# Load semaphores for the two feed-forward biases and the residual reload in the FFN phase

A Trainium2 kernel in raw Bass, reviewed for correctness before it was run.

## The reference

~~~python
import numpy as np
import jax
import jax.numpy as jnp
def _softmax(x, axis=-1):
    return jax.nn.softmax(x, axis=axis)
def _gelu(x):
    return jax.nn.gelu(x, approximate=True)
def _silu(x):
    return jax.nn.silu(x)
def _sigmoid(x):
    return jax.nn.sigmoid(x)
def _layernorm(x, axis=-1, eps=1e-05):
    m = jnp.mean(x, axis=axis, keepdims=True)
    v = jnp.var(x, axis=axis, keepdims=True)
    return (x - m) / jnp.sqrt(v + eps)
def _scatter_add(tgt, idx, src, axis=0):
    return tgt.at[idx].add(src)
def _segment_sum(src, seg, n):
    return jax.ops.segment_sum(src, seg, n)
kernel_name = 'mk_seq_preln_d1_jaxref_r8_6539bb'
def setup_inputs(seed: int=0):
    np.random.seed(seed)
    _w = jnp.asarray
    def _L0_attn_setup():
        import jax, jax.numpy as jnp
        import numpy as np
        D_MODEL = 128
        H = 32
        P = 64
        N = 64
        G = 8
        K = 4
        D_INNER = H * P
        CONV_DIM = D_INNER + 2 * G * N
        D_PROJ = 2 * D_INNER + 2 * G * N + H
        GROUP_SIZE = D_INNER // G
        EPS = 1e-05
        def _rmsnorm(x, w):
            var = jnp.mean(jnp.square(x), axis=-1, keepdims=True)
            return x * jax.lax.rsqrt(var + EPS) * w
        def _silu(x):
            return x * jax.nn.sigmoid(x)
        def _mamba_layer(hidden_states, norm_w, in_proj_w, conv_w, conv_b, dt_bias, A_log, D, gate_norm_w, out_proj_w):
            B_, S, _ = hidden_states.shape
            residual = hidden_states
            x = _rmsnorm(hidden_states, norm_w)
            proj = jnp.einsum('bsd,de->bse', x, in_proj_w)
            z = proj[..., :D_INNER]
            xBC = proj[..., D_INNER:D_INNER + CONV_DIM]
            dt_raw = proj[..., D_INNER + CONV_DIM:]
            xc = jnp.swapaxes(xBC, 1, 2)
            xc = jnp.pad(xc, ((0, 0), (0, 0), (K - 1, 0)))
            xc = jax.lax.conv_general_dilated(xc, conv_w[:, None, :], window_strides=(1,), padding='VALID', dimension_numbers=('NCH', 'OIH', 'NCH'), feature_group_count=CONV_DIM)
            xc = xc + conv_b[None, :, None]
            xBC = _silu(jnp.swapaxes(xc, 1, 2))
            xs = xBC[..., :D_INNER].reshape(B_, S, H, P)
            Bg = xBC[..., D_INNER:D_INNER + G * N].reshape(B_, S, G, N)
            Cg = xBC[..., D_INNER + G * N:].reshape(B_, S, G, N)
            Bh = jnp.repeat(Bg, H // G, axis=2)
            Ch = jnp.repeat(Cg, H // G, axis=2)
            dt = jax.nn.softplus(dt_raw + dt_bias)
            A = -jnp.exp(A_log)
            dA = jnp.exp(dt * A)
            def step(h, inp):
                x_t, B_t, C_t, dA_t, dt_t = inp
                h = dA_t[..., None, None] * h + (dt_t[..., None] * x_t)[..., None] * B_t[:, :, None, :]
                y_t = jnp.einsum('bhpn,bhn->bhp', h, C_t)
                return (h, y_t)
            h0 = jnp.zeros((B_, H, P, N), hidden_states.dtype)
            tm = lambda a: jnp.swapaxes(a, 0, 1)
            _, y = jax.lax.scan(step, h0, (tm(xs), tm(Bh), tm(Ch), tm(dA), tm(dt)))
            y = jnp.swapaxes(y, 0, 1)
            y = y + D[None, None, :, None] * xs
            y = y.reshape(B_, S, D_INNER)
            g = y * _silu(z)
            gg = g.reshape(B_, S, G, GROUP_SIZE)
            var = jnp.mean(jnp.square(gg), axis=-1, keepdims=True)
            g = (gg * jax.lax.rsqrt(var + EPS)).reshape(B_, S, D_INNER) * gate_norm_w
            out = jnp.einsum('bsd,de->bse', g, out_proj_w)
            return residual + out
        key = jax.random.key(seed)
        ks = jax.random.split(key, 6)
        B_, S = (1, 256)
        sc = lambda k, shape, s=0.02: jax.random.normal(k, shape, jnp.float32) * s
        return {'hidden_states': jax.random.normal(ks[0], (B_, S, D_MODEL), jnp.float32), 'norm_w': jnp.ones((D_MODEL,), jnp.float32), 'in_proj_w': sc(ks[1], (D_MODEL, D_PROJ)), 'conv_w': sc(ks[2], (CONV_DIM, K), 0.1), 'conv_b': jnp.zeros((CONV_DIM,), jnp.float32), 'dt_bias': sc(ks[3], (H,), 0.5), 'A_log': jnp.log(jnp.arange(1, H + 1, dtype=jnp.float32)), 'D': jnp.ones((H,), jnp.float32), 'gate_norm_w': jnp.ones((D_INNER,), jnp.float32), 'out_proj_w': sc(ks[4], (D_INNER, D_MODEL))}
    _L0_attn_in = _L0_attn_setup()
    def _L0_ffn_setup():
        import jax, jax.numpy as jnp
        import numpy as np
        LN_EPS = 1e-05
        def layer_norm(x, g, b):
            mu = jnp.mean(x, axis=-1, keepdims=True)
            var = jnp.mean(jnp.square(x - mu), axis=-1, keepdims=True)
            return (x - mu) * jax.lax.rsqrt(var + LN_EPS) * g + b
        def ternary_quant(w):
            scale = 1.0 / jnp.clip(jnp.mean(jnp.abs(w)), 1e-05)
            wq = jnp.clip(jnp.round(w * scale), -1.0, 1.0) / scale
            return w + jax.lax.stop_gradient(wq - w)
        key = jax.random.key(seed)
        ks = jax.random.split(key, 3)
        dim, hidden = (128, 512)
        B, S = (8, 128)
        x = jax.random.normal(ks[0], (B, S, dim), dtype=jnp.float32)
        w1 = jax.random.normal(ks[1], (hidden, dim), dtype=jnp.float32) * 0.02
        w2 = jax.random.normal(ks[2], (dim, hidden), dtype=jnp.float32) * 0.02
        return {'x': x, 'ln1_g': jnp.ones((dim,), jnp.float32), 'ln1_b': jnp.zeros((dim,), jnp.float32), 'w1': w1, 'b1': jnp.zeros((hidden,), jnp.float32), 'ln2_g': jnp.ones((hidden,), jnp.float32), 'ln2_b': jnp.zeros((hidden,), jnp.float32), 'w2': w2, 'b2': jnp.zeros((dim,), jnp.float32)}
    _L0_ffn_in = _L0_ffn_setup()
    _d = {'L0_attn_hidden_states': _L0_attn_in['hidden_states'], 'L0_attn_norm_w': _L0_attn_in['norm_w'], 'L0_attn_in_proj_w': _L0_attn_in['in_proj_w'], 'L0_attn_conv_w': _L0_attn_in['conv_w'], 'L0_attn_conv_b': _L0_attn_in['conv_b'], 'L0_attn_dt_bias': _L0_attn_in['dt_bias'], 'L0_attn_A_log': _L0_attn_in['A_log'], 'L0_attn_D': _L0_attn_in['D'], 'L0_attn_gate_norm_w': _L0_attn_in['gate_norm_w'], 'L0_attn_out_proj_w': _L0_attn_in['out_proj_w'], 'L0_ffn_ln1_g': _L0_ffn_in['ln1_g'], 'L0_ffn_ln1_b': _L0_ffn_in['ln1_b'], 'L0_ffn_w1': _L0_ffn_in['w1'], 'L0_ffn_b1': _L0_ffn_in['b1'], 'L0_ffn_ln2_g': _L0_ffn_in['ln2_g'], 'L0_ffn_ln2_b': _L0_ffn_in['ln2_b'], 'L0_ffn_w2': _L0_ffn_in['w2'], 'L0_ffn_b2': _L0_ffn_in['b2']}
    _x0 = _d['L0_attn_hidden_states']
    _d['L0_attn_hidden_states'] = jax.random.normal(jax.random.fold_in(jax.random.key(seed), 1), (8, 512, 128), dtype=_x0.dtype)
    del _x0
    return _d
def reference(L0_attn_hidden_states, L0_attn_norm_w, L0_attn_in_proj_w, L0_attn_conv_w, L0_attn_conv_b, L0_attn_dt_bias, L0_attn_A_log, L0_attn_D, L0_attn_gate_norm_w, L0_attn_out_proj_w, L0_ffn_ln1_g, L0_ffn_ln1_b, L0_ffn_w1, L0_ffn_b1, L0_ffn_ln2_g, L0_ffn_ln2_b, L0_ffn_w2, L0_ffn_b2):
    def _L0_attn_ref(hidden_states, norm_w, in_proj_w, conv_w, conv_b, dt_bias, A_log, D, gate_norm_w, out_proj_w):
        import jax, jax.numpy as jnp
        import numpy as np
        D_MODEL = 128
        H = 32
        P = 64
        N = 64
        G = 8
        K = 4
        D_INNER = H * P
        CONV_DIM = D_INNER + 2 * G * N
        D_PROJ = 2 * D_INNER + 2 * G * N + H
        GROUP_SIZE = D_INNER // G
        EPS = 1e-05
        def _rmsnorm(x, w):
            var = jnp.mean(jnp.square(x), axis=-1, keepdims=True)
            return x * jax.lax.rsqrt(var + EPS) * w
        def _silu(x):
            return x * jax.nn.sigmoid(x)
        def _mamba_layer(hidden_states, norm_w, in_proj_w, conv_w, conv_b, dt_bias, A_log, D, gate_norm_w, out_proj_w):
            B_, S, _ = hidden_states.shape
            residual = hidden_states
            x = _rmsnorm(hidden_states, norm_w)
            proj = jnp.einsum('bsd,de->bse', x, in_proj_w)
            z = proj[..., :D_INNER]
            xBC = proj[..., D_INNER:D_INNER + CONV_DIM]
            dt_raw = proj[..., D_INNER + CONV_DIM:]
            xc = jnp.swapaxes(xBC, 1, 2)
            xc = jnp.pad(xc, ((0, 0), (0, 0), (K - 1, 0)))
            xc = jax.lax.conv_general_dilated(xc, conv_w[:, None, :], window_strides=(1,), padding='VALID', dimension_numbers=('NCH', 'OIH', 'NCH'), feature_group_count=CONV_DIM)
            xc = xc + conv_b[None, :, None]
            xBC = _silu(jnp.swapaxes(xc, 1, 2))
            xs = xBC[..., :D_INNER].reshape(B_, S, H, P)
            Bg = xBC[..., D_INNER:D_INNER + G * N].reshape(B_, S, G, N)
            Cg = xBC[..., D_INNER + G * N:].reshape(B_, S, G, N)
            Bh = jnp.repeat(Bg, H // G, axis=2)
            Ch = jnp.repeat(Cg, H // G, axis=2)
            dt = jax.nn.softplus(dt_raw + dt_bias)
            A = -jnp.exp(A_log)
            dA = jnp.exp(dt * A)
            def step(h, inp):
                x_t, B_t, C_t, dA_t, dt_t = inp
                h = dA_t[..., None, None] * h + (dt_t[..., None] * x_t)[..., None] * B_t[:, :, None, :]
                y_t = jnp.einsum('bhpn,bhn->bhp', h, C_t)
                return (h, y_t)
            h0 = jnp.zeros((B_, H, P, N), hidden_states.dtype)
            tm = lambda a: jnp.swapaxes(a, 0, 1)
            _, y = jax.lax.scan(step, h0, (tm(xs), tm(Bh), tm(Ch), tm(dA), tm(dt)))
            y = jnp.swapaxes(y, 0, 1)
            y = y + D[None, None, :, None] * xs
            y = y.reshape(B_, S, D_INNER)
            g = y * _silu(z)
            gg = g.reshape(B_, S, G, GROUP_SIZE)
            var = jnp.mean(jnp.square(gg), axis=-1, keepdims=True)
            g = (gg * jax.lax.rsqrt(var + EPS)).reshape(B_, S, D_INNER) * gate_norm_w
            out = jnp.einsum('bsd,de->bse', g, out_proj_w)
            return residual + out
        return _mamba_layer(hidden_states, norm_w, in_proj_w, conv_w, conv_b, dt_bias, A_log, D, gate_norm_w, out_proj_w)
    def _L0_ffn_ref(x, ln1_g, ln1_b, w1, b1, ln2_g, ln2_b, w2, b2):
        import jax, jax.numpy as jnp
        import numpy as np
        LN_EPS = 1e-05
        def layer_norm(x, g, b):
            mu = jnp.mean(x, axis=-1, keepdims=True)
            var = jnp.mean(jnp.square(x - mu), axis=-1, keepdims=True)
            return (x - mu) * jax.lax.rsqrt(var + LN_EPS) * g + b
        def ternary_quant(w):
            scale = 1.0 / jnp.clip(jnp.mean(jnp.abs(w)), 1e-05)
            wq = jnp.clip(jnp.round(w * scale), -1.0, 1.0) / scale
            return w + jax.lax.stop_gradient(wq - w)
        h = layer_norm(x, ln1_g, ln1_b)
        h = jnp.einsum('bsd,hd->bsh', h, ternary_quant(w1)) + b1
        h = jax.nn.gelu(h, approximate=False)
        h = layer_norm(h, ln2_g, ln2_b)
        out = jnp.einsum('bsh,dh->bsd', h, ternary_quant(w2)) + b2
        return out
    x = L0_attn_hidden_states
    x = x + _L0_attn_ref(_layernorm(x, axis=-1), L0_attn_norm_w, L0_attn_in_proj_w, L0_attn_conv_w, L0_attn_conv_b, L0_attn_dt_bias, L0_attn_A_log, L0_attn_D, L0_attn_gate_norm_w, L0_attn_out_proj_w)
    x = x + _L0_ffn_ref(_layernorm(x, axis=-1), L0_ffn_ln1_g, L0_ffn_ln1_b, L0_ffn_w1, L0_ffn_b1, L0_ffn_ln2_g, L0_ffn_ln2_b, L0_ffn_w2, L0_ffn_b2)
    return x
_drawn_inputs = setup_inputs
def setup_inputs(seed=0):
    import zlib
    import numpy as np
    out = dict(_drawn_inputs(seed))
    spreads = {'L0_attn_norm_w': (1.0, 0.2),
     'L0_attn_conv_b': (0.0, 0.1),
     'L0_attn_D': (1.0, 0.2),
     'L0_attn_gate_norm_w': (1.0, 0.2),
     'L0_ffn_ln1_g': (1.0, 0.6),
     'L0_ffn_ln1_b': (0.0, 0.647),
     'L0_ffn_b1': (0.0, 0.1),
     'L0_ffn_ln2_g': (1.0, 0.563),
     'L0_ffn_ln2_b': (0.0, 0.606),
     'L0_ffn_b2': (0.0, 0.1)}
    factors = {'L0_attn_dt_bias': 28.228, 'L0_attn_A_log': 64.0}
    for name, (base, spread) in spreads.items():
        noise = np.random.default_rng([zlib.crc32(name.encode()), seed]).standard_normal(out[name].shape)
        drawn = base * np.exp(spread * noise) if base else spread * noise
        out[name] = jnp.asarray(drawn.astype(out[name].dtype))
    for name, factor in factors.items():
        out[name] = (out[name] * factor).astype(out[name].dtype)
    return out
~~~

## The kernel before

This version failed with a semaphore race:

~~~text
SemaphoreRace: DVE (I-5349) waits for semaphore $211 b_load >= 16, which can be met by SP (I-179) (incremented it to 16) and also by SP (I-183) (incremented it to 48): on hardware the wait may pass after either.
~~~

Parts that the change does not touch are left out, as marked.

~~~python
from contextlib import ExitStack
import numpy as np
import concourse.bass as bass
from concourse import mybir
F32 = mybir.dt.float32
F32R = mybir.dt.float32r
BF16 = mybir.dt.bfloat16
ALU = mybir.AluOpType
ACT = mybir.ActivationFunctionType
AX_X = mybir.AxisListType.X
P = 128
NB, S, DM = 8, 512, 128
H, HP, G, NS, KW = 32, 64, 8, 64, 4
DI = H * HP
CH = S // P
NCH = NB * CH
UNITS, R = G // 2, 4
SLOTS = UNITS * R
TILES = 10
CONVS = 6
HID = 512
HT = HID // P
EPS = 1e-5
MAGIC = 1.5 * 2.0 ** 23
Z0, X0, B0, C0, DT0 = 0, DI, 2 * DI, 2 * DI + G * NS, 2 * DI + 2 * G * NS
DPROJ = DT0 + H
PLAN = [[2], [3, 4], [0, 1], [5]]
CONV_ORDER = [(q, t) for q in range(UNITS) for r in range(R) for t in PLAN[r]]
NCONV = len(CONV_ORDER)
# ... lines 30 to 38 left out
TAP = tap_numbers()
NTAP = len(TAP)
LAG_SSD, LAG_M, LAG_STATE, LAG_Y, LAG_SUM, LAG_VAR, LAG_FACTOR, LAG_NORM, LAG_OUT = 4, 5, 6, 7, 8, 12, 13, 14, 15
QUANT_SLOT = 7
XN_SLOT = 7
XO_SLOT = LAG_OUT
# ... lines 45 to 71 left out
MISC = misc_plan()
PR_ORDER = [(0, 0), (0, 1), (1, 0), (0, 2), (1, 1), (0, 3), (1, 2), (1, 3)]
PIECE = NB * S // 4
ROOT_STEPS = (2, 10)
DT_STEPS = 16
def pr_rest_of(part, piece):
    return PR_ORDER.index((part, piece)) + 1
PROJ = [(4 * q + r, t) for q in range(UNITS) for r in range(R) for t in PLAN[r] + ["z"]]
assert len(PROJ) % 2 == 0
FIRST_BANKS = (0, 4, 1, 5, 6, 7)
# ... lines 82 to 87 left out
def build(nc, hid_in, norm_w, in_w, conv_w, conv_b, dt_bias, a_log, d_skip, gnorm_w, out_w,
          ln1_g, ln1_b, w1, b1, ln2_g, ln2_b, w2, b2, out):
    ctx = ExitStack()
    with ctx:
        def sb(name, shape, dt=F32):
            return ctx.enter_context(nc.sbuf_tensor(name, shape, dt))
        def pb(name, shape, dt=F32):
            return ctx.enter_context(nc.psum_tensor(name, shape, dt))
        def sem(name):
            return ctx.enter_context(nc.semaphore(name))
# ... lines 98 to 116 left out
        aexp = sb("aexp", [P, 2, H])
        w1t = sb("w1t", [P, HID])
        w2t = sb("w2t", [P, HID])
        fg1 = sb("fg1", [P, 1])
        fb1 = sb("fb1", [P, 1])
# ... lines 122 to 126 left out
        xn_dram = nc.dram_tensor("xn_scratch", (P, NCH, DM), F32, kind="Internal").ap()
        res_dram = nc.dram_tensor("residual_scratch", (P, NCH, DM), F32, kind="Internal").ap()
        x1_dram = nc.dram_tensor("x1_scratch", (P, NCH, DM), F32, kind="Internal").ap()
# ... lines 130 to 231 left out
        tap = sem("tap")
        silu_done = sem("silu_done")
        gate_done = sem("gate_done")
        cb_ready = sem("cb_ready")
        cb_copied = sem("cb_copied")
        bt_ready = sem("bt_ready")
        bt_copied = sem("bt_copied")
        xt_ready = sem("xt_ready")
        xdt_done = sem("xdt_done")
        xw_done = sem("xw_done")
        bc_ready = sem("bc_ready")
        scanned = sem("scanned")
        cdec_done = sem("cdec_done")
        pend_done = sem("pend_done")
        m_done = sem("m_done")
        s_ready = sem("s_ready")
        hstep = sem("hstep")
        hbd_done = sem("hbd_done")
        y_ready = sem("y_ready")
        skipped = sem("skipped")
        gated_done = sem("gated_done")
        sq_done = sem("sq_done")
        ssum_step = sem("ssum_step")
        var_ready = sem("var_ready")
        var_copied = sem("var_copied")
        rstd_done = sem("rstd_done")
        rexp_done = sem("rexp_done")
        rbc_ready = sem("rbc_ready")
        rbc_copied = sem("rbc_copied")
        normed = sem("normed")
        out_copied = sem("out_copied")
        xo_ready = sem("xo_ready")
        x1_done = sem("x1_done")
        pr_scan = sem("pr_scan")
        dt_aux = sem("dt_aux")
        out_step = sem("out_step")
        f_loaded = [sem("f_loaded_even"), sem("f_loaded_odd")]
        f_xstats = sem("f_xstats")
        f_xaggr = sem("f_xaggr")
        f_xeps = sem("f_xeps")
        f_xr = sem("f_xr")
        f_xn = sem("f_xn")
        f_xb = sem("f_xb")
        f_t = sem("f_t")
        f_tcopy = sem("f_tcopy")
        f_mm1 = sem("f_mm1")
        f_h = sem("f_h")
        f_gelu = sem("f_gelu")
        f_hstats = sem("f_hstats")
        f_haggr = sem("f_haggr")
        f_heps = sem("f_heps")
        f_hr = sem("f_hr")
        f_nrm = sem("f_nrm")
        f_nt = sem("f_nt")
        f_ntcopy = sem("f_ntcopy")
        f_mm2 = sem("f_mm2")
        f_out = sem("f_out")
        f_stored = sem("f_stored")
        b_load = sem("b_load")
        q_load = sem("q_load")
        q_ones = sem("q_ones")
        q_abs = sem("q_abs")
        q_tot = sem("q_tot")
        q_step = sem("q_step")
        q_t = sem("q_t")
        q_copied = sem("q_copied")
        def after(eng, s, per, b, i):
            if isinstance(b, int) and b * per + i + 1 <= 0:
                return
            eng.wait_ge(s, b * per + (i + 1))
        def raw_t(i):
            return work[:, 1024 * i:1024 * i + 1024].rearrange("p (c d) -> p c d", d=DM)
        qw, qt = conv[:, 0:2, :], conv[:, 2:4, :]
        ones = xn_stage[:, 0, :]
        qs = xn_stage[:, 1, :]
        fx = cbs[:, :, :].rearrange("p a (c d) -> p a c d", d=DM)
        fres = gflat.rearrange("p (c d) -> p c d", d=DM)
        fxn = xdt[:, 0, :].rearrange("p (c d) -> p c d", d=DM)
        fxt = xdt[:, 1, :]
        bias1 = xdt[:, 2, :]
        bias2 = xdt[:, 3, 0:DM]
        fh = gate[:, :, :]
        fge = lm[:, :, :, :].rearrange("p (k a) b s -> p k (a b) s", k=2)
        fnt = cdec[:, :, :]
        fst = sq[:, :]
        bn_x = fst[:, 0:6 * CH].rearrange("p (c k) -> p c k", k=6)
        mv_x = fst[:, 32:32 + 2 * CH].rearrange("p (c k) -> p c k", k=2)
        ve_x, r_x = fst[:, 48:48 + CH], fst[:, 64:64 + CH]
        bn_h = fst[:, 128:128 + 6 * CH].rearrange("p (c k) -> p c k", k=6)
        mv_h = fst[:, 160:160 + 2 * CH].rearrange("p (c k) -> p c k", k=2)
        ve_h, r_h = fst[:, 176:176 + CH], fst[:, 192:192 + CH]
        h_bank = (bank[1], bank[2], bank[6], bank[7])
        def ffn_steps(step, loop):
            for i in range(-1, 2):
                step(i, i % 2, i // 2)
            with loop(1, NB // 2 - 1) as k:
                step(k * 2, 0, k)
                step(k * 2 + 1, 1, k)
            for i in range(NB - 2, NB + 2):
                step(i, i % 2, i // 2)
        def there(i, shift):
            return not isinstance(i, int) or 0 <= i + shift < NB
        def reach(eng, s, value, per, more=0):
            if isinstance(value, int) and value * per + more <= 0:
                return
            eng.wait_ge(s, value * per + more)
        def tile_sources(q):
            found = []
            bsrc = raw_w2[:, P * q:P * q + P]
            csrc = raw_w2[:, G * NS + P * q:G * NS + P * q + P]
            found.append((0, (bsrc, lambda w: w[:, q, 0, :])))
            found.append((1, (csrc, lambda w: w[:, q, 1, :])))
            for t0, at in ((2, X0), (CONVS, Z0)):
                src = raw_w[:, at + 512 * q:at + 512 * q + 512].rearrange("p (a r d) -> p r a d", a=2, r=R)
                found.append((t0, (src, lambda w, t0=t0: w[:, q, t0:t0 + R, :].rearrange("p r (a d) -> p r a d", a=2))))
            return found
        NSMALL = 2 + 2 * UNITS * 4 + 4 + 4
# ... lines 349 to 354 left out
        def _(sp):
# ... lines 356 to 362 left out
            with nc.allow_non_contiguous_dma(reason="small parameters"):
                sp.dma_start(dtb[:, :], dt_bias.rearrange("(o h) -> o h", o=1).broadcast_to([P, H])).then_inc(small_loaded, 16)
                sp.dma_start(alog[:, :], a_log.rearrange("(o h) -> o h", o=1).broadcast_to([P, H])).then_inc(small_loaded, 16)
                for a in range(2):
                    half = slice(HP * a, HP * a + HP)
                    for q in range(UNITS):
                        sp.dma_start(cw[half, q, 2:CONVS, :],
                                     conv_w[0:DI].rearrange("(q a r p) k -> q a p r k", q=UNITS, a=2, r=R)[q, a]).then_inc(small_loaded, 16)
                        sp.dma_start(cb_bias[half, q, 2:CONVS],
                                     conv_b[0:DI].rearrange("(q a r p) -> q a p r", q=UNITS, a=2, r=R)[q, a]).then_inc(small_loaded, 16)
                        sp.dma_start(gnw[half, R * q:R * q + R],
                                     gnorm_w.rearrange("(q a r p) -> q a p r", q=UNITS, a=2, r=R)[q, a]).then_inc(small_loaded, 16)
                        sp.dma_start(dskip[half, R * q:R * q + R],
                                     d_skip.rearrange("(q a r) -> q a r", q=UNITS, a=2)[q, a:a + 1].broadcast_to([HP, R])).then_inc(small_loaded, 16)
                for t, at in ((0, DI), (1, DI + G * NS)):
                    sp.dma_start(cw[:, :, t, :], conv_w[at:at + G * NS].rearrange("(q p) k -> p q k", p=P)).then_inc(small_loaded, 16)
                    sp.dma_start(cb_bias[:, :, t], conv_b[at:at + G * NS].rearrange("(q p) -> p q", p=P)).then_inc(small_loaded, 16)
                sp.dma_start(fg1[:, :], ln1_g.rearrange("(p o) -> p o", o=1)).then_inc(small_loaded, 16)
                sp.dma_start(fb1[:, :], ln1_b.rearrange("(p o) -> p o", o=1)).then_inc(small_loaded, 16)
                sp.dma_start(fg2[:, :], ln2_g.rearrange("(t p) -> p t", p=P)).then_inc(small_loaded, 16)
                sp.dma_start(fb2[:, :], ln2_b.rearrange("(t p) -> p t", p=P)).then_inc(small_loaded, 16)
            for a in range(2):
                src = out_w.rearrange("(q a r p) d -> a p q r d", q=UNITS, a=2, r=R)[a]
                for q in range(UNITS):
                    sp.dma_start(w_out[HP * a:HP * a + HP, R * q:R * q + R, :], src[:, q]).then_inc(wo_loaded, 16)
            for i in range(4):
                sp.wait_ge(xn_done, i + 1)
                sp.dma_start(xn_dram[:, 8 * i:8 * i + 8, :], raw_t(i)).then_inc(xn_stored, 16)
            for i in range(4):
                sp.wait_ge(resid, i + 1)
                sp.dma_start(res_dram[:, 8 * i:8 * i + 8, :], xg[i]).then_inc(res_stored, 16)
            sp.wait_ge(res_stored, 64)
            sp.wait_ge(xn_stored, 64)
            def batch(b):
                if following(b) is not None:
                    sp.wait_ge(xnt_ready, b + 1)
                    sp.dma_start(xn_stage[:, :, :], xn_dram[:, bass.ds((b + 1) * CH, CH), :]).then_inc(staged, 16)
                if not (isinstance(b, int) and b == 0):
                    sp.wait_ge(x1_done, b)
                    sp.dma_start(x1_dram[:, bass.ds((b - 1) * CH, CH), :], r_stage[:, :, :]).then_inc(x1_stored, 16)
                    sp.wait_ge(x1_stored, b * 16)
                if not (isinstance(b, int) and b == NB):
                    sp.dma_start(r_stage[:, :, :], res_dram[:, bass.ds(b * CH, CH), :]).then_inc(res_loaded, 16)
            batch(0)
            with sp.Fori(1, NB - 1) as b:
                batch(b)
            batch(NB - 1)
            sp.wait_ge(silu_done, NB * NCONV)
            sp.dma_start(qw[:, 0, :].rearrange("p (t d) -> p t d", d=DM), w1.rearrange("(t p) d -> p t d", p=P)).then_inc(q_load, 16)
            sp.dma_start(qw[:, 1, :], w2).then_inc(q_load, 16)
            batch(NB)
            out_v = out.rearrange("b (c p) d -> b p c d", p=P)
            def store(j):
                sp.wait_ge(f_out, j + 1)
                sp.dma_start(out_v[bass.ds(j, 1)].rearrange("b p c d -> p (b c) d"), fres[:, bass.ds(j * CH, CH), :]).then_inc(f_stored, 16)
            def step(i, par, k):
                if isinstance(i, int) and i == -1:
                    sp.dma_start(fx[:, 0, :, :], x1_dram[:, 0:CH, :]).then_inc(f_loaded[0], 16)
                if there(i, 2):
                    reach(sp, f_xn, i, CH, CH)
                    sp.dma_start(fx[:, par, :, :], x1_dram[:, bass.ds((i + 2) * CH, CH), :]).then_inc(f_loaded[par], 16)
                if isinstance(i, int) and i == -1:
                    sp.dma_start(bias1[:, :], b1.rearrange("(o h) -> o h", o=1).broadcast_to([P, HID])).then_inc(b_load, 16)
                if isinstance(i, int) and i == 0:
                    sp.dma_start(bias2[:, :], b2.rearrange("(o h) -> o h", o=1).broadcast_to([P, DM])).then_inc(b_load, 16)
                    sp.dma_start(fres, x1_dram).then_inc(b_load, 16)
                if there(i, -2):
                    store(i - 2)
            ffn_steps(step, sp.Fori)
            sp.wait_ge(f_stored, 16 * NB)
        @block.gpsimd
        def _(gp):
            gp.memset(ident4[:, :], 0.0).then_inc(consts, 1)
            gp.memset(ident_b[:, :], 0.0).then_inc(consts, 1)
            gp.memset(sel[:, :, :], 0.0).then_inc(consts, 1)
            gp.memset(neghalf[:, :], -0.5).then_inc(consts, 1)
            gp.memset(inv_dm[:, :], 1.0 / DM).then_inc(consts, 1)
            gp.memset(eps_c[:, :], EPS).then_inc(consts, 1)
            gp.memset(one_c[:, :], 1.0).then_inc(consts, 1)
            gp.memset(zeros, 0.0).then_inc(consts, 1)
            gp.memset(blockones[:, :], 0.0).then_inc(consts, 1)
            gp.memset(hbd[:, :, :, :], 0.0).then_inc(consts, 1)
            gp.wait_ge(consts, 10)
            gp.affine_select(out=ident_b[:, :], in_=ident_b[:, :], compare_op=ALU.not_equal, fill=1.0, base=0,
                             pattern=[[-1, P]], channel_multiplier=1).then_inc(consts, 1)
            i4 = ident4[:, :].rearrange("p (c i) -> p c i", c=CH)
            gp.affine_select(out=i4, in_=i4, compare_op=ALU.not_equal, fill=1.0, base=0,
                             pattern=[[0, CH], [-1, P]], channel_multiplier=1).then_inc(consts, 1)
            for k in range(3):
                gp.wait_ge(consts, 12 + UNITS * k)
                part = sel[32 * k:32 * k + 32, :, :]
                part = part.rearrange("k (q r) (a c) -> k q r a c", r=R, a=2)
                for q in range(UNITS):
                    gp.affine_select(out=part[:, q], in_=part[:, q], compare_op=ALU.not_equal, fill=1.0, base=-8 * q,
                                     pattern=[[-1, R], [-4, 2], [0, P]], channel_multiplier=1).then_inc(consts, 1)
            for a in range(2):
                gp.wait_ge(consts, 12 + 3 * UNITS + a)
                gp.memset(blockones[HP * a:HP * a + HP, a:a + 1], 1.0).then_inc(consts, 1)
            gp.wait_ge(consts, 26)
            for i in range(4):
                gp.wait_ge(t_done, i + 1)
                gp.tensor_tensor(xg[i], xg[i], xc[i], ALU.add).then_inc(resid, 1)
            n_hi = 0
            for q in range(UNITS):
                for t0, src in tile_sources(q):
                    n_hi += 1
                    gp.wait_ge(whi, n_hi)
                    gp.tensor_tensor(src[1](w_lo), src[0], src[1](w_hi).bitcast(F32), ALU.subtract).then_inc(wlo, 1)
            gp.wait_ge(da_part, 3)
            gp.wait_ge(da_rest, 2)
            gp.memset(da_split[0:1, :], 0.0).then_inc(da_split_done, 1)
            gp.wait_ge(pr_rest, len(PR_ORDER))
            def slot(b, n):
                q, r = divmod(n, R)
                if back(b, n, LAG_NORM) is not None:
                    bb, m = back(b, n, LAG_NORM)
                    v = m // R
                    after(gp, rbc_copied, UNITS, bb, v)
                    after(gp, sq_done, SLOTS, bb, m)
                    gp.tensor_tensor(gated[:, v % 2, m % R, :], gated[:, v % 2, m % R, :], rbs[:, :], ALU.mult).then_inc(normed, 1)
                ssd = back(b, n, LAG_M)
                if ssd is not None:
                    bb, m = ssd
                    mq, mr = divmod(m, R)
                    after(gp, xdt_done, SLOTS, bb, m)
                    after(gp, scanned, 2 * SLOTS, bb, 2 * m + 1)
                    after(gp, s_ready, SLOTS, bb, m - 2)
                    for a in range(2):
                        ldec = (lm[:, mr, a, :].rearrange("p (c i) -> p c i", c=CH)[:, 0:CH - 1, P - 1:P]
                                .broadcast_to([P, CH - 1, HP]))
                        gp.tensor_tensor(xw[:, mr % 2, :, HP * a:HP * a + HP],
                                         xdt[:, mr, :].rearrange("p (c d) -> p c d", c=CH)[:, 0:CH - 1, HP * a:HP * a + HP],
                                         ldec, ALU.mult).then_inc(xw_done, 1)
                    after(gp, cb_copied, 2 * UNITS, bb, 2 * mq + 1)
                    after(gp, xw_done, 2 * SLOTS, bb, 2 * m + 1)
                    gp.tensor_tensor(lm[:, mr, :, :], lm[:, mr, :, :], cbs[:, :, :], ALU.mult).then_inc(m_done, 1)
                yy = back(b, n, LAG_SUM)
                if yy is not None and yy[1] % R > 0:
                    bb, m = yy
                    after(gp, sq_done, SLOTS, bb, m)
                    after(gp, ssum_step, 3 * UNITS, bb, 3 * (m // R) + m % R - 2)
                    gp.tensor_tensor(ssum[:, m // R % 2, :], ssum[:, m // R % 2, :], sq[:, :], ALU.add).then_inc(ssum_step, 1)
                if r == 0 and back(b, n, LAG_VAR) is not None:
                    bb, m = back(b, n, LAG_VAR)
                    v = m // R
                    after(gp, var_copied, UNITS, bb, v)
                    after(gp, rexp_done, UNITS, bb, v - 1)
                    gp.tensor_tensor(rtok[:, :], vtok[:, :], neghalf[:, 0:2 * CH], ALU.pow).then_inc(rstd_done, 1)
            for n in range(SLOTS):
                slot(0, n)
            with gp.Fori(1, NB - 1) as b:
                for n in range(SLOTS):
                    slot(b, n)
            for b in (NB - 1, NB):
                for n in range(SLOTS):
                    slot(b, n)
            gp.wait_ge(xo_ready, NB)
            def step(i, par, k):
                if there(i, 1):
                    reach(gp, f_xaggr, i, CH, 2 * CH)
                    gp.tensor_tensor(ve_x, mv_x[:, :, 1], eps_c[:, 0:CH], ALU.add).then_inc(f_xeps, 1)
                    reach(gp, f_xeps, i, 1, 2)
                    reach(gp, f_xn, i, CH, CH)
                    gp.tensor_tensor(r_x, ve_x, neghalf[:, 0:CH], ALU.pow).then_inc(f_xr, 1)
                if there(i, -1):
                    reach(gp, f_haggr, i, CH)
                    gp.tensor_tensor(ve_h, mv_h[:, :, 1], eps_c[:, 0:CH], ALU.add).then_inc(f_heps, 1)
                    reach(gp, f_heps, i, 1)
                    reach(gp, f_nrm, i, CH, -CH)
                    gp.tensor_tensor(r_h, ve_h, neghalf[:, 0:CH], ALU.pow).then_inc(f_hr, 1)
                if isinstance(i, int) and i == 0:
                    gp.wait_ge(b_load, 48)
                    gp.tensor_tensor(fres, fres, bias2[:, :].unsqueeze(1).broadcast_to([P, NCH, DM]), ALU.add).then_inc(f_xb, 1)
            ffn_steps(step, gp.Fori)
        @block.scalar
        def _(act):
            for i in range(4):
                act.wait_ge(cent, i + 1)
                act.activation(raw_t(i), xc[i], ACT.Square).then_inc(sqd, 1)
            for k in range(2):
                act.wait_ge(rstep_v, ROOT_STEPS[k])
                act.activation(root, var_eps, ACT.Sqrt).then_inc(rstep_a, 1)
            for b in range(NB):
                if b == 1:
                    act.wait_ge(w2_loaded, 32)
                    act.activation(raw_w2, raw_w2, ACT.Copy, scale=nw[:, :]).then_inc(w_norm, 1)
                act.wait_ge(xn_t, b + 1)
                if b >= 2:
                    act.wait_ge(dt_mm, b - 1)
                act.activation(xn_cm[b % 2][:, :], bank[b % 2][:, :], ACT.Copy).then_inc(xn_copied, 1)
            act.wait_ge(xnt_ready, 1)
            act.activation(xn_hi[:, 0, :], bank[6][:, :], ACT.Copy).then_inc(hi_done, 1)
            act.wait_ge(dt_raw, 2)
            act.activation(wk[1], wk[0], ACT.Abs).then_inc(raw_parts, 1)
            act.wait_ge(raw_parts, 1)
            act.activation(wk[1], wk[1], ACT.Exp, scale=-1.0).then_inc(dtstep_a, 1)
            act.wait_ge(dt_aux, 2)
            act.activation(aexp[:, :, :], aexp[:, :, :], ACT.Exp).then_inc(dtstep_a, 1)
            act.wait_ge(w_loaded, 16)
            act.activation(raw_w, raw_w, ACT.Copy, scale=nw[:, :]).then_inc(w_norm, 1)
            act.wait_ge(w_norm, 2)
            for q in range(UNITS):
                for t0, src in tile_sources(q):
                    act.activation(src[1](w_hi), src[0], ACT.Copy).then_inc(whi, 1)
            act.wait_ge(wo_loaded, 16 * 2 * UNITS)
            act.wait_ge(small_loaded, NSMALL * 16)
            for k in range(SLOTS):
                act.activation(w_out[:, k, :], w_out[:, k, :], ACT.Copy, scale=gnw[:, k:k + 1]).then_inc(wo_scaled, 1)
            act.wait_ge(dtstep_v, DT_STEPS)
            act.activation(wk[4], wk[4], ACT.Exp, scale=-1.0).then_inc(dtstep_a, 1)
            act.wait_ge(dtstep_a, 3)
            act.wait_ge(xn_stored, 64)
            parts = da_split.rearrange("p (c k h) -> p c k h", k=3, h=H)
            def da_copy(k):
                act.wait_ge(da_rest, k)
                act.activation(parts[:, :, k, :], (wk[4], wk[2], wk[3])[k].rearrange("p (c h) -> p c h", h=H), ACT.Copy).then_inc(da_part, 1)
            def pr_copies(high, mid):
                if high is not None:
                    act.wait_ge(pr_scan, (high + 1) * 2 * CH)
                    act.activation(pr_parts[0:H, PIECE * high:PIECE * (high + 1)], prod[:, PIECE * high:PIECE * (high + 1)], ACT.Copy).then_inc(pr_high, 1)
                if mid is not None:
                    act.wait_ge(pr_rest, pr_rest_of(0, mid))
                    tok = slice(PIECE * mid, PIECE * (mid + 1))
                    act.activation(pr_parts[H:2 * H, tok], prod_rest[:, tok], ACT.Copy).then_inc(pr_mid, 1)
                    act.wait_ge(pr_mid, mid + 1)
                    act.activation(prod[:, tok], pr_parts[H:2 * H, tok], ACT.Copy).then_inc(pr_back, 1)
            def da_rows(i):
                act.wait_ge(da_t, i + 1)
                act.activation(da_parts[:, S * i:S * i + S], bank[6 + i % 2][0:96, 0:S // 2].bitcast(BF16), ACT.Copy).then_inc(da_copied, 1)
            da_copy(0)
# ... lines 593 to 599 left out
            def slot(b, n):
# ... lines 601 to 645 left out
                if r == 1 and back(b, n, LAG_FACTOR) is not None:
# ... lines 647 to 649 left out
                    after(act, rbc_ready, UNITS, bb, v - 1)
                    act.activation(rexp[:, :, :], rtok[:, :].unsqueeze(2).broadcast_to([P, 2 * CH, HP]), ACT.Copy).then_inc(rexp_done, 1)
                ssd = back(b, n, LAG_SSD)
                if n == XN_SLOT and following(b) is not None:
# ... lines 654 to 731 left out
        def _(dve):
            V = nc.vector
            for i in range(4):
# ... lines 735 to 739 left out
                V.tensor_tensor(xc[i], xg[i],
                                stat[:, 32 + 8 * i:40 + 8 * i].unsqueeze(2).broadcast_to([P, 8, DM]),
                                ALU.subtract).then_inc(cent, 1)
            for i in range(4):
# ... lines 744 to 768 left out
            def scaled(out, i, factor):
                return V.tensor_tensor(out, xc[i], factor[:, 8 * i:8 * i + 8].unsqueeze(2).broadcast_to([P, 8, DM]), ALU.mult)
            for i in range(4):
                scaled(raw_t(i), i, r12).then_inc(xn_done, 1)
# ... lines 773 to 787 left out
            for k in range(2):
                V.tensor_tensor(raw3[:, 16 * k:16 * k + 16, :], bank[2 + k][:, :].rearrange("p (c h) -> p c h", h=H),
                                dtb[:, :].unsqueeze(1).broadcast_to([P, 16, H]), ALU.add).then_inc(dt_raw, 1)
            dve.wait_ge(hi_done, 1)
            V.tensor_tensor(xn_lo[:, 0, :], bank[6][:, :], xn_hi[:, 0, :].bitcast(F32), ALU.subtract).then_inc(lo_done, 1)
# ... lines 793 to 804 left out
            w4 = wk[4].rearrange("p (c h) -> p c h", h=H)
            chain(V.tensor_tensor(w4, dt_all[:, :, :], aexp[:, 0:1, :].broadcast_to([P, NCH, H]), ALU.mult))
            chain(V.tensor_scalar(wk[4], wk[4], 200.0, None, ALU.min))
            chain(V.tensor_tensor(w4, w4, aexp[:, 1:2, :].broadcast_to([P, NCH, H]), ALU.mult))
            assert step == DT_STEPS, step
            parts = da_split.rearrange("p (c k h) -> p c k h", k=3, h=H)
# ... lines 811 to 845 left out
            def slot(b, n):
# ... lines 847 to 856 left out
                def x_times_dt():
# ... lines 858 to 860 left out
                    dt_b = (dt_all[:, bass.ds(bb * CH, CH), 8 * mq + mr:8 * mq + mr + 5:4]
                            .unsqueeze(3).broadcast_to([P, CH, 2, HP]))
                    V.tensor_tensor(xdt[:, mr, :].rearrange("p (c a d) -> p c a d", c=CH, a=2),
                                    misc_of("xt", n).rearrange("p (c a d) -> p c a d", c=CH, a=2),
# ... lines 865 to 949 left out
                    dve.wait_ge(res_loaded, bb * 16 + 16)
                    xs = r_stage[:, :, :]
                    V.tensor_tensor(xs, misc_of("xo", n).rearrange("p (c d) -> p c d", d=DM), xs, ALU.add).then_inc(x1_done, 1)
            slot(0, 0)
            left(1, 3)
            for n in range(1, SLOTS):
                slot(0, n)
            with dve.Fori(1, NB - 1) as b:
                for n in range(SLOTS):
                    slot(b, n)
            def quantise():
                qn = 0
                def qchain(ins):
                    nonlocal qn
                    qn += 1
                    ins.then_inc(q_step, 1)
                    dve.wait_ge(q_step, qn)
                V.memset(ones, 1.0).then_inc(q_ones, 1)
                dve.wait_ge(q_tot, 1)
                mean, scale, inv = qs[:, 4:6], qs[:, 8:10], qs[:, 12:14]
                qchain(V.tensor_scalar(mean, bank[0][:, 0:2], 1.0 / (HID * DM), EPS, ALU.mult, ALU.max))
                qchain(V.reciprocal(scale, mean))
                qchain(V.reciprocal(inv, scale))
                for k in range(2):
                    w, t = qw[:, k, :], qt[:, k, :]
                    qchain(V.tensor_scalar(t, w, scale[:, k:k + 1], 2.0, ALU.mult, ALU.min))
                    qchain(V.tensor_scalar(t, t, -2.0, MAGIC, ALU.max, ALU.add))
                    qchain(V.tensor_scalar(t, t, MAGIC, None, ALU.subtract))
                    qchain(V.tensor_scalar(t, t, 1.0, -1.0, ALU.min, ALU.max))
                    qchain(V.scalar_tensor_tensor(out=t, in0=t, scalar=inv[:, k:k + 1], in1=w, op0=ALU.mult, op1=ALU.subtract))
                    qchain(V.tensor_tensor(w, w, t, ALU.add))
            for b in (NB - 1, NB):
                for n in range(SLOTS):
                    slot(b, n)
                    if (b, n) == (NB, QUANT_SLOT):
                        quantise()
            dve.wait_ge(xo_ready, NB)
            def step(i, par, k):
                def last_aggr(mv, bn, s):
                    V.bn_aggr(mv[:, CH - 1, :], bn[:, CH - 1, :]).then_inc(s, 1)
                if there(i, 1):
                    for c in range(CH):
                        if c == 0:
                            reach(dve, f_loaded[1 - par], k + par, 16, 16)
                            reach(dve, f_xn, i, CH, CH)
                        else:
                            reach(dve, f_xstats, i, CH, CH + c)
                        V.bn_stats(bn_x[:, c, :], fx[:, 1 - par, c, :]).then_inc(f_xstats, 1)
                        if c > 0:
                            V.bn_aggr(mv_x[:, c - 1, :], bn_x[:, c - 1, :]).then_inc(f_xaggr, 1)
                    reach(dve, f_xstats, i, CH, 2 * CH)
                    if not there(i, 0):
                        last_aggr(mv_x, bn_x, f_xaggr)
                if there(i, 0):
                    for c in range(CH):
                        reach(dve, f_mm1, i, CH, c + 1)
                        reach(dve, f_gelu, i, CH, c + 1 - CH)
                        if isinstance(i, int) and i == 0:
                            dve.wait_ge(b_load, 16)
                        V.tensor_tensor(fh[:, c, :], h_bank[c][:, :], bias1[:, :], ALU.add).then_inc(f_h, 1)
                        if c == 0 and there(i, 1):
                            last_aggr(mv_x, bn_x, f_xaggr)
                if there(i, -1):
                    for c in range(CH):
                        reach(dve, f_gelu, i, CH, c + 1 - CH)
                        reach(dve, f_hstats, i, CH, c - CH)
                        if c == 0:
                            reach(dve, f_nrm, i, CH, -CH)
                        V.bn_stats(bn_h[:, c, :], fge[:, 1 - par, c, :]).then_inc(f_hstats, 1)
                        if c > 0:
                            V.bn_aggr(mv_h[:, c - 1, :], bn_h[:, c - 1, :]).then_inc(f_haggr, 1)
                    reach(dve, f_hstats, i, CH)
                if there(i, 1):
                    reach(dve, f_xr, i, 1, 2)
                    reach(dve, f_t, i, 1, 1)
                    for c in range(CH):
                        V.tensor_scalar(fxn[:, c, :], fx[:, 1 - par, c, :], mv_x[:, c, 0:1], r_x[:, c:c + 1],
                                        ALU.subtract, ALU.mult).then_inc(f_xn, 1)
                        if c == 0 and there(i, -1):
                            last_aggr(mv_h, bn_h, f_haggr)
                elif there(i, -1):
                    last_aggr(mv_h, bn_h, f_haggr)
                if there(i, -2):
                    reach(dve, f_mm2, i, 1, -1)
                    dve.wait_ge(f_xb, 1)
                    place = fres[:, bass.ds((i - 2) * CH, CH), :]
                    V.tensor_tensor(place, bank[5][:, :].rearrange("p (c d) -> p c d", d=DM), place, ALU.add).then_inc(f_out, 1)
                if there(i, -1):
                    reach(dve, f_hr, i, 1)
                    for c in range(CH):
                        V.tensor_scalar(fge[:, 1 - par, c, :], fge[:, 1 - par, c, :], mv_h[:, c, 0:1], r_h[:, c:c + 1],
                                        ALU.subtract, ALU.mult).then_inc(f_nrm, 1)
            ffn_steps(step, dve.Fori)
        @block.tensor
        def _(pe):
            MM, TR = nc.tensor.matmul, nc.tensor.transpose
            pe.wait_ge(consts, 26)
            def transpose_xn(src, dst):
                for c in range(CH):
                    last = TR(dst[:, P * c:P * c + P], src[:, c, :], ident)
                last.then_inc(xnt_ready, 1)
            def dt_products(b):
                pe.wait_ge(xn_copied, b + 1)
                pe.wait_ge(w_norm, 1)
                for c in range(CH):
                    at = H * (CH * (b % 4) + c)
                    last = MM(bank[2 + b // 4][:, at:at + H], xn_cm[b % 2][:, P * c:P * c + P], w_dt, start=True, stop=True)
                last.then_inc(dt_mm, 1)
            for b in range(NB):
                pe.wait_ge(xn_done, b // 2 + 1)
                if b >= 2:
                    pe.wait_ge(xn_copied, b - 1)
                for c in range(CH):
                    last = TR(bank[b % 2][:, P * c:P * c + P], raw_t(b // 2)[:, CH * (b % 2) + c, :], ident)
                last.then_inc(xn_t, 1)
                if b >= 1:
                    dt_products(b - 1)
# ... lines 1067 to 1316 left out
_INS = ["L0_attn_hidden_states", "L0_attn_norm_w", "L0_attn_in_proj_w", "L0_attn_conv_w", "L0_attn_conv_b",
# ... lines 1318 to 1320 left out
def kernel(**inputs):
# ... lines 1322 to 1326 left out
    for name in _INS:
        a = _np.ascontiguousarray(inputs[name])
        arrays[f"in_{name}"] = a
        args.append(nc.dram_tensor(f"in_{name}", a.shape, mybir.dt.from_np(a.dtype), kind="ExternalInput").ap())
    out = nc.dram_tensor("out_tokens", (NB, S, DM), F32, kind="ExternalOutput").ap()
# ... lines 1332 to 1335 left out
~~~

## The change

The FFN phase loads the first bias `bias1`, the second bias `bias2` and the whole residual `fres` on the SP queue while the first tiles are being normalised. This version gives `bias1` its own semaphore, `b1_load`, so that the Vector engine's add of the first bias waits on that load alone. `b_load` now covers only `bias2` and `fres`, and GpSimd waits for both of them before it folds `bias2` into the residual.

~~~diff
--- before.py
+++ after.py
@@ -286,8 +286,9 @@
         f_ntcopy = sem("f_ntcopy")
         f_mm2 = sem("f_mm2")
         f_out = sem("f_out")
         f_stored = sem("f_stored")
+        b1_load = sem("b1_load")
         b_load = sem("b_load")
         q_load = sem("q_load")
         q_ones = sem("q_ones")
         q_abs = sem("q_abs")
@@ -421,9 +422,9 @@
                 if there(i, 2):
                     reach(sp, f_xn, i, CH, CH)
                     sp.dma_start(fx[:, par, :, :], x1_dram[:, bass.ds((i + 2) * CH, CH), :]).then_inc(f_loaded[par], 16)
                 if isinstance(i, int) and i == -1:
-                    sp.dma_start(bias1[:, :], b1.rearrange("(o h) -> o h", o=1).broadcast_to([P, HID])).then_inc(b_load, 16)
+                    sp.dma_start(bias1[:, :], b1.rearrange("(o h) -> o h", o=1).broadcast_to([P, HID])).then_inc(b1_load, 16)
                 if isinstance(i, int) and i == 0:
                     sp.dma_start(bias2[:, :], b2.rearrange("(o h) -> o h", o=1).broadcast_to([P, DM])).then_inc(b_load, 16)
                     sp.dma_start(fres, x1_dram).then_inc(b_load, 16)
                 if there(i, -2):
@@ -530,9 +531,9 @@
                     reach(gp, f_heps, i, 1)
                     reach(gp, f_nrm, i, CH, -CH)
                     gp.tensor_tensor(r_h, ve_h, neghalf[:, 0:CH], ALU.pow).then_inc(f_hr, 1)
                 if isinstance(i, int) and i == 0:
-                    gp.wait_ge(b_load, 48)
+                    gp.wait_ge(b_load, 32)
                     gp.tensor_tensor(fres, fres, bias2[:, :].unsqueeze(1).broadcast_to([P, NCH, DM]), ALU.add).then_inc(f_xb, 1)
             ffn_steps(step, gp.Fori)
         @block.scalar
         def _(act):
@@ -1004,9 +1005,9 @@
                     for c in range(CH):
                         reach(dve, f_mm1, i, CH, c + 1)
                         reach(dve, f_gelu, i, CH, c + 1 - CH)
                         if isinstance(i, int) and i == 0:
-                            dve.wait_ge(b_load, 16)
+                            dve.wait_ge(b1_load, 16)
                         V.tensor_tensor(fh[:, c, :], h_bank[c][:, :], bias1[:, :], ALU.add).then_inc(f_h, 1)
                         if c == 0 and there(i, 1):
                             last_aggr(mv_x, bn_x, f_xaggr)
                 if there(i, -1):
~~~

## The check

The check is the build for the chip, then a run in the instruction-level simulator with its race detector on. The run must end, and the outputs must be finite and agree with the reference within bounds. The ways it can end:

A. it passes
B. a data race: two accesses to the same memory (SBUF, PSUM or DRAM) that nothing orders, a PSUM bank conflict among them
C. a semaphore race: a wait that different increments can meet, or an increment or clear that is not ordered with a wait and can change what the wait sees
D. deadlock or hang: instructions wait on each other for ever, whether the build finds the cycle, the simulator stops, or the run times out
E. NaN or inf turns up in an output or on the way
F. wrong values: finite, but they differ from the reference by more than the check allows
G. a read of memory that was never written or still holds another tile's data, or an access out of bounds
H. the build refuses the kernel: no space, an operand or instruction that the hardware rules do not allow, or a check of the builder such as low-precision accumulation
I. the chip stops the program with an error

## The review, before the run

**The split semaphore.** In the old version three DMAs counted on `b_load`, and DVE waited for 16, a partial sum. The Trainium skill's page "DMA: Bandwidth & Descriptors" says an intermediate value does not tell which transfer has landed.
- `b1_load` now has one increment in the whole program, the `bias1` DMA at SP step -1. Its only shown waits are `dve.wait_ge(b1_load, 16)` for c = 0..3 at i = 0. One increment of 16 meets all four.
- Later steps read `bias1` after those waits in DVE program order.
- `b_load` has two increments, `bias2` and `fres`, both at SP step 0, total 32. `gp.wait_ge(b_load, 32)` needs both, so their order does not matter. `w2_loaded` at 32 and `xn_stored` at 64 use the same full-sum form.
- GpSimd never reads `bias1`, so dropping 48 to 32 loses no ordering it needs. A stale 48 in omitted code would hang.

**Hang at step 0.** SP issues `bias2` and `fres` after `reach(sp, f_xn, 0, CH, CH)`, which is f_xn >= 4. DVE reaches 4 in step -1, which needs only f_loaded[0] >= 16 and f_xr >= 1. GpSimd gives f_xr = 1 in its own step -1, before the `b_load` wait. There is no cycle.

**`fres` (over `gflat`).** SP writes it after `x1_done` reached NB, so the last use of `gated` is behind it through `xo_ready`. GpSimd adds after `b_load`. DVE adds after `dve.wait_ge(f_xb, 1)` and f_mm2 >= i-1. SP stores tile j after f_out >= j+1. All x1 stores were waited for with `x1_stored`, so the reload reads finished DRAM.

**`bias1`, `bias2`, `fxn`, `fxt` (over `xdt`).** These are four separate slices, and SP and DVE enter them only after the last batch is done. Safe.

**`fx` double buffer.** SP loads tile i+2 into half i%2 after f_xn >= 4i+4, when tile i is normalised. DVE's waits for tiles 0, 1, 2 are f_loaded[0] >= 16, f_loaded[1] >= 16, f_loaded[0] >= 32. The DMA that would pass 16 on the even semaphore needs f_xn >= 4, after the first wait. Two loads never race on one parity.

**Statistics.** f_xstats, f_xaggr, f_xeps and f_xr for tile i+1 reach 4i+8, 4i+8, i+2 and i+2, which are the values waited for. `r_x` is rewritten only after f_xn >= 4i+4. On the hidden side, f_haggr >= 4i, f_hr >= i and f_nrm >= 4i-4 agree with tile i-1. The slices of `sq` used as `fst` do not overlap. At i = 7 and 8 `last_aggr` moves to the `elif` branch, so f_haggr still reaches 32.

**Loop trips.** Steps are -1, 0, 1, then k = 1, 2 for i = 2..5, then 6..9. That gives eight loads, eight f_out and eight stores. The last wait, `16 * NB` = 128, is the full sum.

**`fh` and banks.** `fh` chunk c is rewritten after f_gelu >= 4i+c-3, when tile i-1's chunk has been read. f_mm1 >= 4i+c+1 guards the bank read. The PE side, which must wait on f_h and f_out before rewriting banks, is omitted.

**Semaphore budget.** `b_load` was number 211. The names listed after it bring the top to about 220 with the extra one, below 256.

**Numerics.** The change touches none. One layer norm in place of two differs by about eps. The ternary rounding clamps to ±2 before `MAGIC`, which is sound. Ties are too rare to matter.

**Least trust.** The omitted PE and ACT FFN steps deserve the least. The earlier run stopped around FFN step 0, so the reuse of `fge`, `fnt` and bank 5 in steps 2 to 9 may not have run in this arrangement. The counts visible on DVE, GpSimd and SP are consistent with a correct counterpart.

Chances: A 76%, B 6%, C 5%, D 3%, E 1%, F 6%, G 1%, H 1%, I 1%.

Forecast: A

## The result

The version passed the check.

## Why

**The new pair of semaphores.** In the version before, `bias1`, `bias2` and `fres` all counted on `b_load`, and the tool found that DVE's wait for 16 "can be met by SP (I-179) (incremented it to 16) and also by SP (I-183) (incremented it to 48)". SP issued all three DMAs without waiting for the first to land, so 16 did not identify `bias1`. The Trainium skill's page "DMA: Bandwidth & Descriptors" gives the reason: a DMA's increments arrive engine by engine, and two transfers in flight on one semaphore can fill each other's count.

Now `bias1` alone increments `b1_load`, and `dve.wait_ge(b1_load, 16)` asks for all that is ever added. `bias2` and `fres` add 16 each to `b_load`, and `gp.wait_ge(b_load, 32)` asks for the whole 32. A wait for the full sum can pass in one way only, whatever order the transfers finish in.

The printed change touches only this area. The version before failed on this wait and the version after passes, so the runs settle that point.

**The lowered GpSimd count.** GpSimd adds `bias2` to `fres` and reads no `bias1`, so it loses no ordering it needs. Had the 48 stayed, the wait would have exceeded the total of 32 and GpSimd would have hung (not run). Had DVE kept waiting on `b_load` for 16, `bias2` or `fres` could have met it before `bias1` landed (not run).

**No cycle at step 0.** In SP's code order, `bias1` comes in step -1. Step 0 has a wait for f_xn >= 4, then `bias2` and `fres`. DVE produces those four in its step -1, from f_loaded[0] >= 16 and f_xr >= 1. GpSimd gives that f_xr in its own step -1, ahead of the `b_load` wait.

**Other DMA waits on partial sums.** The waits for the tile loads also ask for partial sums: 16, 32 and 48 on each `f_loaded`, before the full 64. These hold because the next load of the same parity is issued only after f_xn >= 4i+4, and DVE reaches that count only after it has waited for the earlier load of that parity. With one semaphore for both parities, tiles 0 and 1 would be in flight together, and a wait for 16 would be ambiguous again (not run). In the printed lines `f_stored` is waited for once, at 128, its full sum over eight stores.

**The residual's path.** `sp.wait_ge(x1_stored, b * 16)` finishes each store before the reload from `x1_dram`. GpSimd's add follows `b_load`, DVE's add follows `dve.wait_ge(f_xb, 1)`, and each store follows `sp.wait_ge(f_out, j + 1)`.

**What stays open.** The PE and ACT sides of the FFN loop and the definition of `gflat` are left out above. That they agree with the printed counts rests on the pass, not on reading. The pass also gives no margin for the numeric comparison.

## On a chip

A simulator pass does not show how close the values come on a chip: the skill page "ScalarE: Activation LUTs" says ScalarE's functions come from piecewise cubic tables that are not fp32-exact, and nothing shown says how the simulator evaluates them. The ordering of the bias loads should carry over, since both waits ask for the full sum of their semaphore. No chip run is shown.

## The review in hindsight

The forecast was right. The deciding step was to count every increment against every wait on the two semaphores: one DMA on `b1_load` against a wait for 16, and two on `b_load` against a wait for 32, "so their order does not matter". That is the property the version before lacked.

The review also checked the opposite danger, a hang, by following f_xn >= 4 back to GpSimd's step -1. It then turned to the similar partial waits on `f_loaded` and found the f_xn wait that keeps one load per parity in flight.

The least trust went to the omitted PE and ACT steps, which was reasonable, because the earlier failure came at the `bias1` wait of step 0 and said nothing about later steps. The pass covers them now.

One place was stated more firmly than the printed lines allow. The review took `fres` to share storage with `gated` from the name `gflat`, whose definition is left out. Nothing in the result contradicts it.

## What to carry to other kernels

When several DMAs count on one semaphore, check for each wait whether it asks for the full sum of every DMA issued up to the last one it needs, and, if more DMAs follow, which dependency keeps the next one from being issued before that wait has passed or the DMAs it counts have landed. A consumer that needs only one of several loads in flight should have a semaphore for that load alone, or wait for the full sum. After splitting a semaphore, recount every wait on both halves: one left at the old total can never be met, and one left on the wrong half does not wait for its own load.
